# A change to a kernel

A Trainium2 kernel in raw Bass. Each change is traced through the code before it is run; then its result is given, and at the end why.

## The inputs

From the reference program:

~~~python
kernel_name = 'mk_cond_resid_d2_seqx_r2_552d44'
~~~

The reference program's inputs, by name, type and shape:

~~~text
x: float32 [4, 1024, 512]
itok_B_0_15: int32 [4]
itok_B_0_2: int32 [4]
L0_cond_fc1_w: float32 [2048, 512]
L0_cond_fc1_b: float32 [2048]
L0_cond_fc2_w: float32 [384, 2048]
L0_cond_fc2_b: float32 [384]
L0_cond_experts_w: float32 [16, 128, 2048]
L0_cond_experts_b: float32 [16, 128]
L1_cond_W1: float32 [512, 128]
L1_cond_b1: float32 [128]
L1_cond_v: float32 [128]
~~~

## The kernel

This version passes the check below. Parts that the changes do not touch are left out, as marked.

~~~python
import concourse.bass as bass
from concourse import mybir
from contextlib import ExitStack
NB, SEQ, D = 4, 1024, 512
HID, SHARED, PART = 2048, 384, 128
A = 128
P = 128
TT = 512
HC, DC, OC = HID // P, D // P, D // P
CH = SEQ // P
CT = TT // P
NEG = -1.0e30
GROUPS = 4
OUTS = 4
BC = CH // 2
# ... lines 16 to 24 left out
KH = DC // 2
W = KH * P
A11, A12, S3, A22, S1, S2, S4 = range(7)
B11, B21, B22, T1, T2, T3, T4 = range(7)
BLOCKS = 7
P1, P5, P6, P3, P7, P2, P4 = range(7)
W_OF = {P1: A11, P5: S1, P6: S2, P3: S4, P7: S3, P2: A12, P4: A22}
X_OF = {P1: B11, P5: T1, P6: T2, P3: B22, P7: T3, P2: B21, P4: T4}
X_USER = {x: p for p, x in X_OF.items()}
IN_A = (P1, P6, P7, P4)
W_GROUPS = [(0, 1, P1), (4, 7, P3), (1, 2, P2), (2, 4, P4)]
GROUP_OF = {P1: 0, P5: 1, P6: 1, P3: 1, P7: 3, P2: 2, P4: 3}
# ... lines 37 to 49 left out
POST_P = {(0, 2): [("ysum", oc) for oc in range(OC)], (1, 0): [("x1", oc) for oc in range(OC)], (1, 1): [("attn",)],
          (1, 2): [("xn", 0), ("xn", 1)], (2, 0): [("score",), ("xn", 2)], (2, 1): [("xn", 3), ("stats",)],
          (2, 2): [("bc", 0)], (3, 0): [("bc", 1), ("expE",), ("expPW", 0)], (3, 1): [("sums",), ("sums1",)],
          (4, 0): [("expPW", 1)], (4, 1): [("den", 0, CH), ("pool", 0)], (4, 2): [("pool", 1)],
          (5, 0): [("pool", 2), ("pool", 3)], (5, 1): [("pool", 4)], (5, 2): [("pool", 5)], (6, 0): [("pool", 6)],
          (6, 1): [("pool", 7)]}
POST_U = {1: [("ysum", oc) for oc in range(OC)], 2: [("x1", 0)], 3: [("x1", 1)], 4: [("x1", 2)], 5: [("x1", 3)],
          6: [("attn",)], 7: [("xn", 0)], 8: [("xn", 1)], 9: [("xn", 2)], 10: [("xn", 3)], 11: [("score",)]}
# ... lines 58 to 77 stand in the diff
        nonlocal job
        out = []
        for task in tasks:
            out.append((task, job))
# ... lines 82 to 98 left out
JB, JB_TAIL = 2, 8
# ... lines 100 to 102 left out
def bank_of(kind, pos):
    return pos % JB_TAIL if kind == "tail" else (pos if kind == "first" else J0 + pos) % JB
def bank_turn(kind, b, pos):
    if kind == "tail":
        return pos // JB_TAIL + ((J0 + (NB - 1) * J) // JB if pos % JB_TAIL < JB else 0)
    return pos // JB if kind == "first" else b * (J // JB) + ((J0 + pos) // JB - J // JB)
def at(kind, place, task):
    return next(pos for (where, _, _), tasks in BODIES[kind].items() for k, pos in tasks if where == place and k == task)
# ... lines 111 to 115 left out
def build(nc, x, tok_e, tok_t, fc1_w, fc2_w, exp_w, exp_b, W1, biases, out):
# ... lines 117 to 119 left out
    with ctx:
        begins = {}
# ... lines 122 to 137 left out
        hst = sb("hst", [P, HC, TT])
        hs = sb("hs", [P, HSR, 2, TT], f32r)
        x1T = sb("x1T", [P, OC, TT])
        xnh, xnl = sb("xnh", [P, CH, D], f32r), sb("xnl", [P, CH, D], f32r)
        W1h, W1l = sb("W1h", [P, DC, A], f32r), sb("W1l", [P, DC, A], f32r)
        Ph, Pl = sb("Ph", [P, CH, P], f32r), sb("Pl", [P, CH, P], f32r)
        Ws = sb("Ws", [P, CH, P], f32r)
# ... lines 145 to 154 left out
        ty = sb("ty", [P, 1], i32)
# ... lines 156 to 169 left out
        Pf = x1T[:, 0:2, :].rearrange("p a n -> p (a n)")
        Wf = x1T[:, 2:4, :].rearrange("p a n -> p (a n)")
# ... lines 172 to 179 left out
        b12h, b12l = xnl[:, 0:2, :], xnl[:, 2:4, :]
        W1raw = xnlf[:, 0, :]
        xhead = [hst[:, 8 + i, :] for i in range(4)]
# ... lines 183 to 188 stand in the diff
        hp = [hA, hF, jb[0], jb[1]]
        xr_in, xhead_in = [sem(f"xr_in{i}") for i in range(4)], [sem(f"xhead_in{i}") for i in range(4)]
        xres_in = [sem(f"xres_in{i}") for i in range(OC)]
# ... lines 192 to 194 left out
        ex_in, ex_out = sem("ex_in"), [sem(f"ex_out{i}") for i in range(2)]
        bias_in, expb_in, W1_in, type_in = sem("bias_in"), sem("expb_in"), sem("W1_in"), sem("type_in")
        out_put = [sem(f"out_put{i}") for i in range(OUTS)]
        const_done, mask_done = sem("const_done"), sem("mask_done")
# ... lines 199 to 201 left out
        bank_read = [sem(f"bank_read{i}") for i in range(JB_TAIL)]
        fc1_done, fc2_done = sem("fc1_done"), sem("fc2_done")
        snap_done, add_done, gelu_done = sem("snap_done"), sem("add_done"), sem("gelu_done")
        hshi, hslo = sem("hshi"), sem("hslo")
        w1hi, w1lo, w2hi, w2lo = sem("w1hi"), sem("w1lo"), sem("w2hi"), sem("w2lo")
        exhi, exlo = sem("exhi"), sem("exlo")
        w1sum = sem("w1sum")
        W1hi, W1lo = sem("W1hi"), sem("W1lo")
        xsum, hsum, xhi, xlo, xnhi = sem("xsum"), sem("hsum"), sem("xhi"), sem("xlo"), sem("xnhi")
        b12hi, b12lo, plain_in = sem("b12hi"), sem("b12lo"), sem("plain_in")
        ysum, x1hi, x1lo = sem("ysum"), sem("x1hi"), sem("x1lo")
        chain = sem("chain")
        exp_done = sem("exp_done")
        passed = sem("passed")
        Ehi, Elo = sem("Ehi"), sem("Elo")
        PWhi, Plo, Wlo = sem("PWhi"), sem("Plo"), sem("Wlo")
        sumhi = sem("sumhi")
        rd_done, row_sum, xfull_done = sem("rd_done"), sem("row_sum"), sem("xfull_done")
        NCHAIN, DIAG, EF = 10, 2, 4
        def wait(eng, s, value):
            if not (isinstance(value, int) and value <= 0):
                eng.wait_ge(s, value)
        def wait_used(eng, kind, b, pos):
            eng.wait_ge(bank_read[bank_of(kind, pos)], bank_turn(kind, b, pos) + 1)
        def gate(eng, s, value):
            wait(eng, s, value)
            eng.sem_inc(passed, 1)
# ... lines 229 to 233 left out
        def half_of(place, b):
            return (0, b * 2) if place == "u" else (1, b * 2 + (-1))
# ... lines 236 to 243 left out
        def units(b, n, per=1, more=0):
            return b * (UNITS * per) + (n * per + more)
# ... lines 246 to 249 left out
        def batch_of(ap, b):
            return ap[bass.ds(b, 1)]
        block = ctx.enter_context(nc.Block())
        @block.sync
        def _(sp):
# ... lines 255 to 288 left out
            def load_ex(b, k, e):
                gate(sp, exlo, b * 4 + k)
                sp.dma_start(exr.rearrange("p (c n) -> p c n", c=4),
                             batch_of(exp_w, e)[:, :, 4 * k:4 * k + 4, :].rearrange("o p c n -> (o p) c n")
                             ).then_inc(ex_in, 16)
            def put_ex(b, k):
                gate(sp, exlo, b * 4 + (k + 1))
                tiles = slice(4 * (k % 2), 4 * (k % 2) + 4)
                for i, part_ in enumerate((Ph, Pl)):
                    sp.dma_start(batch_of(exs, b + 1)[:, 4 * k:4 * k + 4, :, i, :].rearrange("o c p n -> p (o c) n"),
                                 part_[:, tiles, :].bitcast(f32)).then_inc(ex_out[k % 2], 16)
# ... lines 300 to 311 left out
            def expert_of(b):
                return sp.value_load(batch_of(tok_e, b).rearrange("(o n) -> o n", o=1), min_val=0, max_val=exp_w.shape[0] - 1)
            def first_step(p, e, e1):
# ... lines 315 to 344 left out
                if p == PAIRS - 1:
                    load_x(0, 0, 3)
                    load_x(0, 0, 2)
                    for n in (12, 13):
                        sp.wait_ge(fc2_done, units(0, n, OC, OC))
                        sp.wait_ge(w2_out[n % W2R], 32 * (n // W2R + 1))
                        load_w2(0, n + 4)
                if p > 0:
# ... lines 353 to 369 stand in the diff
                            load_x(b, 0, 0)
# ... lines 371 to 390 stand in the diff
                        tiles, split, total = X_LOADS[u]
                        gate(sp, xlo, splits_of_x(b + 1, split))
                        gate(sp, xsum, sums_of_x(b, total))
                        for j in tiles:
                            load_x(b, 1, j)
                    if u == 12:
                        gate(sp, job_done, job_of(kind, b, at(kind, "u", ("xn", CT - 1))) + 1)
                        for oc in range(OC):
                            load_residual(b, 1, oc)
                    if u == 14:
                        for i in range(2):
                            gate(sp, ex_out[i], b * 64 + 64)
                    gate(sp, fc2_done, units(b, n, OC, OC))
# ... lines 404 to 413 stand in the diff
                e1 = expert_of((b + 1) % NB)
                for p in range(PAIRS):
                    if kind == "first":
                        first_step(p, e, e1)
                    else:
                        loop_step(b, p, e1)
                second_half(kind, b)
            def load_x_head(j, k):
                i, t = X_BLOCK_ROWS[j]
                to, done = (xr, xr_in) if k == 0 else (xhead, xhead_in)
# ... lines 424 to 433 stand in the diff
            load_w1raw(1)
            load_x_head(3, 0)
            load_x_head(3, 1)
            e = expert_of(0)
# ... lines 438 to 440 left out
            for i in range(OUTS):
                sp.wait_ge(out_put[i], 16 * NB * CH // OUTS)
            for i in range(4):
                sp.wait_ge(xr_in[i], 16 * (2 * NB + 1))
# ... lines 445 to 450 stand in the diff
        def _(pool):
            counted = [0]
            def link(ins):
# ... lines 454 to 461 left out
            def sum_w1(p):
                raw = w1raw[p % 2]
                pool.wait_ge(w1raw_in[p % 2], 16 * (p // 2 + 1))
                wait(pool, w1lo, 4 * p - 2 if p > 1 else 0)
                nc.gpsimd.tensor_tensor(wS[:, 0, :], raw[:, 2, :], raw[:, 3, :], ALU.add).then_inc(w1sum, 1)
# ... lines 467 to 518 left out
            def part(kind, b):
# ... lines 520 to 531 left out
                then(nc.gpsimd.tensor_scalar(tyf[:, 3:4], tyf[:, 3:4], -1.0, 1.0, ALU.mult, ALU.add))
                then(nc.gpsimd.tensor_scalar(kt[:, :], KS[:, :], tyf[:, 2:3], None, ALU.mult))
                then(nc.gpsimd.tensor_scalar(TM[:, :], KP[:, :], tyf[:, 1:2], None, ALU.mult))
                then(nc.gpsimd.tensor_tensor(TM[:, :], TM[:, :], kt[:, :], ALU.add))
                then(nc.gpsimd.tensor_scalar(kt[:, :], KC[:, :], tyf[:, 3:4], None, ALU.mult))
# ... lines 537 to 548 stand in the diff
                        for task, pos in LOOP["p", p, k]:
                            if task[0] == "pool":
                                c = task[1]
                                wait_used(pool, kind, b, pos)
                                nc.gpsimd.tensor_tensor(oo[:, c % OUTS, :], oo[:, c % OUTS, :], xnl[:, c, :].bitcast(f32),
                                                        ALU.add).then_inc(row_sum, 1)
            run(pool, part)
        @block.tensor
        def _(pe):
            def three(ps, ah, al, bh, bl, first, last, onto=False):
                nc.tensor.matmul(ps, ah, bh, start=first, stop=False, skip_group_check=onto)
                nc.tensor.matmul(ps, ah, bl, start=False, stop=False, skip_group_check=onto)
                return nc.tensor.matmul(ps, al, bh, start=False, stop=last, skip_group_check=onto)
            def product(kind, b, p, i):
                bank, w, x_, g = hA if i in IN_A else hF, W_OF[i], X_OF[i], GROUP_OF[i]
                if kind == "first":
# ... lines 565 to 571 stand in the diff
                elif i in (P6, P3, P7):
                    pe.wait_ge(snap_done, stage(b, p, {P6: 1, P3: 2, P7: 3}[i]))
                else:
                    pe.wait_ge(add_done, stage(b, p, {P2: 1, P4: 2}[i]))
                for k in range(KH):
# ... lines 577 to 579 left out
                    last = three(bank[:, :], w1c[:, w, 0, cols], w1c[:, w, 1, cols], xch[:, x_, k, :], xcl[:, x_, k, :],
                                 k == 0 and i in (P1, P5, P2), k == KH - 1, i not in (P1, P5, P2))
                last.then_inc(fc1_done, 1)
            def plain_pair():
                for i, (w, x_, m) in enumerate(PLAIN):
                    pe.wait_ge(w1lo, PLAIN_W.index(w) + 1)
                    for k in range(KH):
                        if x_ == B12:
                            pe.wait_ge(b12lo, k + 1)
                        else:
                            pe.wait_ge(xlo, HEAD_SPLITS.index((x_, k)) + 1)
                        xh, xl = (b12h[:, k, :], b12l[:, k, :]) if x_ == B12 else (xch[:, x_, k, :], xcl[:, x_, k, :])
                        cols = slice(k * P, (k + 1) * P)
                        last = three(hp[m][:, :], w1c[:, w, 0, cols], w1c[:, w, 1, cols], xh, xl, i < 4 and k == 0, i >= 4 and k == KH - 1)
                    if i > 0:
                        last.then_inc(fc1_done, 1)
            def fc2(kind, b, n, oc):
                own = n if n >= 0 else UNITS + n
                s, slot, hslot = own % HC, own % W2R, own % HSR
                if oc == 0:
                    pe.wait_ge(hslo, units(b, n, 1, 1))
# ... lines 601 to 605 left out
                        pe.wait_ge(w2_in[slot], w2_turn("loop", b - 1, own) * 32)
                if s == 0:
                    wait(pe, ysum, (b * 2 + own // HC) * OC + (oc + 1 - OC))
# ... lines 609 to 614 stand in the diff
                bank = jb[bank_of(kind, pos)]
                t, T = half_of(place, b)
                wait(pe, bank_read[bank_of(kind, pos)], bank_turn(kind, b, pos))
                if task[0] == "xn":
                    c = task[1]
                    if kind == "first" and c == 0:
                        pe.wait_ge(const_done, 1)
                    pe.wait_ge(ysum, T * OC + OC)
# ... lines 623 to 634 stand in the diff
                        pe.wait_ge(vz_done, 1)
                    for i in range(CT):
                        last = nc.tensor.matmul(bank[0:CH, 0:P], vz[:, t * CT + i, :], th[t][:, i * P:(i + 1) * P],
                                                start=(i == 0), stop=(i == CT - 1))
                elif task[0] == "stats":
# ... lines 640 to 642 left out
                    last = nc.tensor.matmul(bank[:, 2 * CH:2 * CH + 1], rep[:, :, :].rearrange("c g k -> c (g k)"),
                                            F8[:, P:P + 1], start=True, stop=True)
                elif task[0] == "bc":
                    pe.wait_ge(chain, b * NCHAIN)
                    for i in range(CT):
                        c = task[1] * CT + i
                        last = nc.tensor.matmul(bank[:, i * P:(i + 1) * P], ident[0:CH, c:c + 1].to_broadcast([CH, P]),
                                                m8[:, :], start=True, stop=True)
                elif task[0] == "sums":
                    pe.wait_ge(Elo, b)
                    wait_used(pe, kind, b, at(kind, place, ("xn", CT - 1)))
                    for c in range(CH):
                        nc.tensor.matmul(bank[:, :], E4[:, c, :], xnh[:, c, :], start=(c == 0), stop=False)
                        last = nc.tensor.matmul(bank[:, :], E4[:, c, :], xnl[:, c, :], start=False, stop=(c == CH - 1))
                elif task[0] == "sums1":
                    last = nc.tensor.matmul(bank[:, 0:2], E1[:, :, :].rearrange("p g c -> p (g c)"), ones2[:, :],
                                            start=True, stop=True)
                elif task[0] == "den":
                    _, c0, c1 = task
                    pe.wait_ge(Plo, b * 2 + (c1 // BC - 2))
                    pe.wait_ge(Wlo, b * 2 + (c1 // BC - 2))
                    wait_used(pe, kind, b, at(kind, place, ("sums1",)))
                    for c in range(c0, c1):
                        two = bank[:, 2 * c:2 * c + 2]
                        nc.tensor.matmul(two, Ph[:, c, :], ones2[:, :], start=True, stop=False)
                        nc.tensor.matmul(two, Pl[:, c, :], ones2[:, :], start=False, stop=False)
# ... lines 669 to 675 stand in the diff
                def group(i):
                    fc2(kind, b, 2 * p - 2 + i // OC, i % OC)
                def jobs(k):
# ... lines 679 to 699 left out
                jobs(2)
            def part(kind, b):
                if kind == "tail":
# ... lines 703 to 709 stand in the diff
                    step(kind, b, p)
                for u in range(HC):
                    for oc in range(OC):
                        fc2(kind, b, HC - 2 + u, oc)
# ... lines 714 to 717 left out
        def _(act):
            def hi(out_, in_):
                return nc.scalar.activation(out_, in_, ACT.Copy)
            def split_w1(p, g):
                lo_, hi_, i = W_GROUPS[g]
                raw = wS[:, 0:3, :] if g == 1 else w1raw[p % 2][:, lo_:hi_, :]
                if g in (0, 2):
                    act.wait_ge(w1raw_in[p % 2], 16 * (p // 2 + 1))
                else:
                    act.wait_ge(w1sum, 4 * p + (3 if g == 1 else 4) - 4)
                if p > 1:
                    act.wait_ge(fc1_done, products(0, p - 1, i))
                    act.wait_ge(w1_out[g], 16 * (p - 1))
                elif g != 1:
                    act.wait_ge(fc1_done, {0: 2, 2: 6, 3: 7}[g])
                hi(w1c[:, lo_:hi_, 0, :], raw).then_inc(w1hi, 1)
            def split_plain(w):
                act.wait_ge(plain_in if w in (A11, A21) else w1raw_in[0], 16)
                hi(w1c[:, w, 0, :], w1raw[0][:, w, :]).then_inc(w1hi, 1)
            def split_w2(n):
                slot = n % W2R
                act.wait_ge(w2raw_in[n % 4], 32 * (n // 4 + 1))
                if n >= W2R:
                    act.wait_ge(fc2_done, units(0, n - W2R, OC, OC))
                    act.wait_ge(w2_out[slot], 32 * (n // W2R))
                hi(w2c[:, slot, 0, :], w2raw[n % 4]).then_inc(w2hi, 1)
            def snap(kind, b, p, i):
                bank, to, order = {P1: (hA, gb[:, 0, :], 1), P5: (hF, hst[:, 2 * p + 1, :], 2), P6: (hA, hst[:, 2 * p, :], 3)}[i]
# ... lines 746 to 756 left out
            def gelu(b, p, order):
                m = 2 * p + (order in (2, 4))
                tile = {1: hst[:, 2 * p, :], 2: hst[:, 2 * p + 1, :], 3: gb[:, 0, :], 4: gb[:, 1, :]}[order]
                if order < 4:
                    act.wait_ge(add_done, stage(b, p, order))
                else:
                    act.wait_ge(fc1_done, products(b, p, P4))
                    wait(act, hslo, units(b, 2 * p, 1, 0))
                nc.scalar.activation(tile, hA[:, :] if order == 4 else tile, ACT.Gelu, bias=bcol[:, R_FC1 + m:R_FC1 + m + 1]
                                     ).then_inc(gelu_done, 1)
            def gelu_plain(m):
                tile, done = [(gb[:, 0, :], 4), (gb[:, 1, :], 5), (hst[:, 0, :], 6), (hst[:, 1, :], 7)][m]
                act.wait_ge(fc1_done, done)
                nc.scalar.activation(tile, hp[m][:, :], ACT.Gelu, bias=bcol[:, R_FC1 + m % 2:R_FC1 + m % 2 + 1]
                                     ).then_inc(gelu_done, 1)
# ... lines 772 to 782 left out
            def task_part(kind, b, place, task, pos):
                t, T = half_of(place, b)
                bank = jb[bank_of(kind, pos)]
                if task[0] in ("xn", "attn", "sums", "sums1"):
                    act.wait_ge(job_done, job_of(kind, b, pos) + 1)
                if task[0] == "xc":
# ... lines 789 to 791 left out
                    else:
                        act.wait_ge(xsum, sums_of_x(b, 4 * k + X_SUMS.index(x_)))
                    act.wait_ge(fc1_done, products(b, PAIRS - 1, X_USER[x_]))
                    hi(xch[:, x_, k, :], xr[X_TILE[x_]]).then_inc(xhi, 1)
                elif task[0] == "ex":
                    k = task[1]
                    act.wait_ge(ex_in, b * 64 + 16 * (k + 1))
                    if k == 0:
                        act.wait_ge(xlo, splits_of_x(b, NX - 1))
                    wait(act, ex_out[k % 2], b * 64 + 32 * (k // 2))
                    hi(Ph[:, 4 * (k % 2):4 * (k % 2) + 4, :].rearrange("p c n -> p (c n)"), exr).then_inc(exhi, 1)
                elif task[0] == "W1":
                    act.wait_ge(W1_in, 16)
                    hi(W1h[:, :, :].rearrange("p c a -> p (c a)"), W1raw).then_inc(W1hi, 1)
                elif task[0] == "x1":
                    oc = task[1]
                    act.wait_ge(ysum, T * OC + (oc + 1))
                    if oc == 0 and kind == "first":
# ... lines 810 to 818 stand in the diff
                    nc.scalar.activation(th[t], bank[:, :], ACT.Tanh, bias=bcol[:, R_B1:R_B1 + 1]
                                         ).then_inc(bank_read[bank_of(kind, pos)], 1)
                elif task[0] == "expE":
# ... lines 822 to 841 stand in the diff
                        task_part(kind, b, "p", task, pos)
                if kind == "first" and p == 0:
                    return
                early = kind == "first" and p == 1
                snap(kind, b, p, P1)
# ... lines 847 to 856 left out
                if early:
                    split_head(T4, 0)
                    split_head(T4, 1)
                    split_h(b, 1)
                    split_w2(1)
# ... lines 862 to 877 stand in the diff
                    split_w1(p + 1, 3)
                tasks(2)
# ... lines 880 to 886 stand in the diff
                for u in range(HC):
                    split_h(b, HC + u)
                    for task, pos in BODIES[kind]["u", u, 0]:
                        task_part(kind, b, "u", task, pos)
            def split_head(x_, k):
                src, landed = (xr, xr_in) if k == 0 else (xhead, xhead_in)
                if x_ in (B11, B21, B22):
                    act.wait_ge(landed[X_TILE[x_]], 16)
                else:
                    act.wait_ge(hsum, X_SUMS.index(x_) * KH + k + 1)
                hi(xch[:, x_, k, :], src[X_TILE[x_]]).then_inc(xhi, 1)
            def split_b12(k):
# ... lines 899 to 906 stand in the diff
            split_b12(1)
            split_plain(A12)
            split_head(B21, 0)
            split_head(B21, 1)
# ... lines 911 to 913 left out
            split_head(T1, 0)
            split_head(T1, 1)
            split_w1(1, 0)
            split_w1(1, 1)
# ... lines 918 to 926 stand in the diff
            run(act, part)
        @block.vector
        def _(dve):
            def lo(out_, in_, hi_):
                return nc.vector.tensor_tensor(out_, in_, hi_.bitcast(f32), ALU.subtract)
            def task_part(kind, b, place, task, pos):
                t, T = half_of(place, b)
                bk = bank_of(kind, pos)
                bank, used = jb[bk], bank_read[bk]
# ... lines 936 to 939 left out
                elif task[0] == "xc":
                    k, x_ = task[1] // BLOCKS, X_SPLITS[task[1] % BLOCKS]
                    dve.wait_ge(xhi, splits_of_x(b + 1, task[1]))
                    lo(xcl[:, x_, k, :], xr[X_TILE[x_]], xch[:, x_, k, :]).then_inc(xlo, 1)
                elif task[0] == "ex":
                    k = task[1]
                    dve.wait_ge(exhi, b * 4 + (k + 1))
                    tiles = slice(4 * (k % 2), 4 * (k % 2) + 4)
                    lo(Pl[:, tiles, :].rearrange("p c n -> p (c n)"), exr, Ph[:, tiles, :].rearrange("p c n -> p (c n)")
                       ).then_inc(exlo, 1)
                elif task[0] == "W1":
                    dve.wait_ge(W1hi, 1)
                    lo(W1l[:, :, :].rearrange("p c a -> p (c a)"), W1raw, W1h[:, :, :].rearrange("p c a -> p (c a)")
                       ).then_inc(W1lo, 1)
# ... lines 954 to 958 left out
                elif task[0] == "ysum":
                    oc = task[1]
                    bias = (bcol[:, R_FC2 + oc:R_FC2 + oc + 1] if oc < OC - 1 else
                            bcol[:, bass.ds(b + (R_EXP + (0 if place == "u" else -1)), 1)])
                    if kind == "first":
                        dve.wait_ge(expb_in, 16 * NB)
                    dve.wait_ge(xres_in[oc], T * 16 + 16)
                    done = (HC - 2) * OC + 2 * oc + 2 if kind == "tail" else (HC - 1) * OC + oc + 1
                    dve.wait_ge(fc2_done, T * (HC * OC) + done)
                    nc.vector.scalar_tensor_tensor(x1T[:, oc, :], yb[oc][:, :], bias, x1T[:, oc, :],
                                                   ALU.add, ALU.add).then_inc(ysum, 1)
                elif task[0] == "x1":
                    oc = task[1]
# ... lines 972 to 978 stand in the diff
                    lo(xnl[:, c, :], bank[:, :], xnh[:, c, :]).then_inc(used, 1)
                elif task[0] == "score":
                    if t == 0:
                        nc.vector.tensor_copy(s8a[:, :], bank[0:CH, 0:P]).then_inc(used, 1)
                    else:
                        nc.vector.tensor_tensor(s8[:, :], bank[0:CH, 0:P], s8a[:, :], ALU.add).then_inc(used, 1)
                        wait_used(dve, kind, b, pos)
                        maxima(b)
                elif task[0] == "stats":
                    nc.vector.tensor_copy(st[:, :], bank[:, 0:2 * CH + 1]).then_inc(used, 1)
                    dve.wait_ge(mask_done, b)
                    wait_used(dve, kind, b, pos)
                    row_maxima(b)
                elif task[0] == "bc":
# ... lines 993 to 996 left out
                    half = slice(task[1] * TT, (task[1] + 1) * TT)
# ... lines 998 to 1002 left out
                elif task[0] == "expE":
# ... lines 1004 to 1006 left out
                    for gr in range(GROUPS - 1):
                        last = nc.vector.tensor_copy(diagonal[:, 32 * gr:32 * gr + (CH - 1) * (P + 1) + 1:P + 1], Ef[:, :])
# ... lines 1009 to 1014 left out
                elif task[0] == "expPW":
                    h = task[1]
                    half, cs = slice(h * TT, (h + 1) * TT), slice(h * BC, (h + 1) * BC)
                    dve.wait_ge(PWhi, b * 4 + (2 * h - 3))
                    lo(Pl[:, cs, :].rearrange("p c n -> p (c n)"), Pf[:, half], Ph[:, cs, :].rearrange("p c n -> p (c n)")
                       ).then_inc(Plo, 1)
                    dve.wait_ge(PWhi, b * 4 + (2 * h - 2))
                    third = Ws[64:96, cs, :].rearrange("p c n -> p (c n)")
                    lo(third, Wf[64:96, half], third).then_inc(Wlo, 1)
                elif task[0] == "sums":
                    dve.wait_ge(sumhi, b * 2 - 1)
                    lo(Bs[32:64, :], bank[32:64, :], Bs[32:64, :]).then_inc(used, 1)
                elif task[0] == "sums1":
                    dve.wait_ge(sumhi, b * 2)
                    lo(B1s[32:64, :], bank[32:64, 0:2], B1s[32:64, :]).then_inc(used, 1)
                elif task[0] == "den":
                    cs = slice(task[1], task[2])
                    nc.vector.tensor_tensor(rd[:, cs], bank[:, 2 * task[1]:2 * task[2]].rearrange("p (c k) -> p c k", k=2)[:, :, 0],
                                            TM[:, CNT][:, cs], ALU.mult).then_inc(used, 1)
                    wait_used(dve, kind, b, pos)
                    nc.vector.reciprocal(rd[:, cs], rd[:, cs]).then_inc(rd_done, 1)
                elif task[0] == "pool":
                    c = task[1]
                    if c >= OUTS and kind != "tail":
                        dve.wait_ge(out_put[c % OUTS], b * (16 * CH // OUTS) + 16 * (c // OUTS - CH // OUTS))
# ... lines 1040 to 1046 stand in the diff
                    nc.vector.scalar_tensor_tensor(oo[:, c % OUTS, :], bank[:, :], rd[:, c:c + 1], xnh[:, c, :].bitcast(f32),
                                                   ALU.mult, ALU.add).then_inc(used, 1)
            def sum_of_x(b, k, x_):
                to, a, c = {T1: (0, 1, 0), T3: (1, 3, 1), T2: (3, 3, 0), T4: (2, 2, 3)}[x_]
# ... lines 1051 to 1053 left out
                if split_before is not None:
                    dve.wait_ge(xlo, splits_of_x(b + 1, k * BLOCKS + X_SPLITS.index(split_before)))
                wait(dve, xsum, sums_of_x(b, 4 * k + X_SUMS.index(x_) - 1))
# ... lines 1057 to 1075 left out
            def split_w1(p, g):
                lo_, hi_, _ = W_GROUPS[g]
                raw = wS[:, 0:3, :] if g == 1 else w1raw[p % 2][:, lo_:hi_, :]
                dve.wait_ge(w1hi, 4 * p + g + 1)
                lo(w1c[:, lo_:hi_, 1, :], raw, w1c[:, lo_:hi_, 0, :]).then_inc(w1lo, 1)
            def split_w2(n):
                slot = n % W2R
                dve.wait_ge(w2hi, n + 1)
                lo(w2c[:, slot, 1, :], w2raw[n % 4], w2c[:, slot, 0, :]).then_inc(w2lo, 1)
            def add(b, p, order):
                tile, bank, i = {1: (hst[:, 2 * p, :], hF, P3), 2: (hst[:, 2 * p + 1, :], hA, P7), 3: (gb[:, 0, :], hF, P2)}[order]
                dve.wait_ge(fc1_done, products(b, p, i))
                dve.wait_ge(snap_done, stage(b, p, 3))
                nc.vector.tensor_tensor(tile, bank[:, :], tile, ALU.add).then_inc(add_done, 1)
            def split_h(b, n):
                s = n % HC
                tile = gb[:, s % 2, :] if n < HC else hst[:, s, :]
                dve.wait_ge(hshi, units(b, n, 1, 1))
                lo(hs[:, n % HSR, 1, :], tile, hs[:, n % HSR, 0, :]).then_inc(hslo, 1)
            def step(kind, b, p):
# ... lines 1096 to 1100 left out
                if kind == "first" and p == 1:
                    add(b, p, 1)
                    split_head(T4, 0)
                    split_head(T4, 1)
                    add(b, p, 2)
                    split_h(b, 1)
# ... lines 1107 to 1126 stand in the diff
                    split_w1(p + 1, 2)
                    split_w1(p + 1, 3)
                tasks(2)
# ... lines 1130 to 1136 stand in the diff
                for u in range(HC):
                    split_h(b, HC + u)
                    for task, pos in BODIES[kind]["u", u, 0]:
                        task_part(kind, b, "u", task, pos)
            def split_plain(w):
                dve.wait_ge(w1hi, PLAIN_W.index(w) + 1)
                lo(w1c[:, w, 1, :], w1raw[0][:, w, :], w1c[:, w, 0, :]).then_inc(w1lo, 1)
            def split_head(x_, k):
                src = xr if k == 0 else xhead
                dve.wait_ge(xhi, HEAD_SPLITS.index((x_, k)) + 1)
                lo(xcl[:, x_, k, :], src[X_TILE[x_]], xch[:, x_, k, :]).then_inc(xlo, 1)
            def split_b12(k):
                dve.wait_ge(b12hi, k + 1)
                lo(b12l[:, k, :], (xr if k == 0 else xhead)[1], b12h[:, k, :]).then_inc(b12lo, 1)
            def sum_head(x_, k):
# ... lines 1152 to 1156 left out
                if split_before is None:
                    dve.wait_ge(b12lo, k + 1)
                else:
# ... lines 1160 to 1167 stand in the diff
            split_b12(1)
            sum_head(T1, 0)
            sum_head(T1, 1)
# ... lines 1171 to 1220 left out
~~~

## The check

Each version is built for the chip and then run in the instruction-level simulator with its race detector on. The run must end, and the outputs must be finite and agree with the reference within bounds. A version can fail by a data race, a semaphore race, a deadlock, NaN or inf, wrong values, a read of memory that it has not written, or a refusal by the build. The simulator fills memory that was never written with NaN and refuses most reads of bytes that still belong to an earlier tile.

## Change 1, to the kernel above

~~~diff
--- before.py
+++ after.py
@@ -58,20 +58,22 @@
 PREP_U = {0: [("xc", 0), ("xs", 0)], 2: [("xc", 1), ("xs", 1)], 3: [("xc", 2)], 4: [("xc", 3), ("xs", 2)],
           5: [("xc", 4), ("xc", 5)], 6: [("xs", 3)], 7: [("xc", 6)], 8: [("xc", 7), ("xs", 4)], 9: [("xc", 8), ("xs", 5)],
           10: [("xc", 9)], 11: [("xc", 10), ("xs", 6)], 12: [("xc", 11), ("xc", 12)], 13: [("xs", 7)], 14: [("xc", 13)]}
-EX_P = [(0, 0), (0, 1), (1, 1), (1, 2)]
+EX_P = [(0, 1), (1, 0), (1, 2), (2, 1)]
 EX_FIRST = [(2, 1), (3, 1), (4, 1), (5, 1)]
 FIRST_P = {(6, 0): [("W1",)]}
 X_LOADS = {5: ((0, 1), 3, 2), 7: ((3,), 4, 3), 8: ((2,), 6, 3)}
 TAIL_ORDER = [("ysum", oc) for oc in range(OC)] + [("x1", oc) for oc in range(OC)] + [
-    ("attn",), ("xn", 0), ("score",), ("xn", 1), ("xn", 2), ("stats",), ("xn", 3), ("expE",), ("bc", 0), ("bc", 1),
+    ("xn", 0), ("xn", 1), ("attn",), ("xn", 2), ("xn", 3), ("score",), ("stats",), ("expE",), ("bc", 0), ("bc", 1),
     ("expPW", 0), ("expPW", 1), ("sums",), ("sums1",), ("den", 0, BC)] + [("pool", c) for c in range(BC)] + [
     ("den", BC, CH)] + [("pool", c) for c in range(BC, CH)]
 TAIL_ACT = [("x1", oc) for oc in range(OC)] + [
-    ("attn",), ("xn", 0), ("xn", 1), ("xn", 2), ("expE",), ("xn", 3), ("expPW", 0), ("expPW", 1), ("sums",), ("sums1",)]
+    ("xn", 0), ("xn", 1), ("attn",), ("xn", 2), ("xn", 3), ("full", 0), ("full", 1), ("expE",), ("full", 2), ("full", 3),
+    ("exp", 0), ("PW", 0), ("exp", 1), ("sums",), ("sums1",), ("PW", 1)]
 TAIL_DVE = [("ysum", 0), ("ysum", 1), ("x1", 0), ("ysum", 2), ("x1", 1), ("ysum", 3), ("x1", 2), ("x1", 3), ("xn", 0),
-            ("score",), ("stats",), ("xn", 1), ("expE",), ("xn", 2), ("xn", 3), ("bc", 0), ("bc", 1),
-            ("expPW", 0), ("expPW", 1), ("sums",), ("sums1",), ("den", 0, BC)] + [("pool", c) for c in range(BC)] + [
+            ("xn", 1), ("score",), ("xn", 2), ("stats",), ("expE",), ("xn", 3), ("bc", 0), ("bc", 1),
+            ("expPW", 0), ("sums",), ("sums1",), ("expPW", 1), ("den", 0, BC)] + [("pool", c) for c in range(BC)] + [
             ("den", BC, CH)] + [("pool", c) for c in range(BC, CH)]
+FULL_BEFORE = {("bc", 1): 1, ("sums",): 2, ("sums1",): 3, ("pool", 0): 4}
 def body(kind):
     rows, job = {}, 0
     def numbered(tasks):
@@ -183,6 +185,8 @@
         xfull, last_rows = hst[:, 0:CH, :], hst[:, CH:2 * CH, :]
         th = [gb[:, 0, :], exth[:, 1, :]]
         x1h, x1l = [xnh[:, :CT, :], xnh[:, CT:, :]], [xnl[:, :CT, :], xnl[:, CT:, :]]
+        x1e = nc.alloc_sbuf_tensor_at("x1e", [P, 2, OC, TT], f32r, offset=begins["hst"] + CH * TT * 4)
+        x1he, x1le = x1e[:, 0, :, :], x1e[:, 1, :, :]
         yb = [pb(f"y{i}") for i in range(OC)]
         hA, hF = pb("hA"), pb("hF")
         jb = [pb(f"j{i}") for i in range(JB)] + [hA, hF] + yb
@@ -353,17 +357,22 @@
                     put_w1(p + 1, 2)
                     put_w1(p + 1, 3)
             def loop_step(b, p, e1):
-                if p == 0:
-                    load_ex(b, 0, e1)
                 load_w1(b, p, 0)
                 if p == PAIRS - 1:
                     for oc in range(OC):
                         gate(sp, out_put[oc], b * (16 * CH // OUTS))
                         load_residual(b, 0, oc)
+                def next_ex(k):
+                    if (p, k) in EX_P:
+                        i = EX_P.index((p, k))
+                        put_ex(b, i)
+                        if i < 3:
+                            load_ex(b, i + 1, e1)
                 for k in range(3):
                     put_rows("loop", b, LOOP["p", p, k])
                     if k == 0:
                         load_w1(b, p, 1)
+                        next_ex(0)
                         gate(sp, fc2_done, units(b, 2 * p - 2, OC, OC))
                         load_w2(b, 2 * p + 2)
                         if p == PAIRS - 1:
@@ -371,20 +380,19 @@
                             load_x(b, 0, 1)
                     elif k == 1:
                         load_w1(b, p, 2)
+                        next_ex(1)
                         load_w1(b, p, 3)
                         gate(sp, fc2_done, units(b, 2 * p - 1, OC, OC))
                         load_w2(b, 2 * p + 3)
                         if p == PAIRS - 1:
                             load_x(b, 0, 3)
                             load_x(b, 0, 2)
-                    if (p, k) in EX_P:
-                        i = EX_P.index((p, k))
-                        put_ex(b, i)
-                        if i < 3:
-                            load_ex(b, i + 1, e1)
+                next_ex(2)
                 if p == PAIRS - 2:
                     gate(sp, job_done, job_of("loop", b, at("loop", "p", ("pool", CH - 1))) + 1)
             def second_half(kind, b):
+                gate(sp, mask_done, b)
+                sp.dma_start(ty[:, :], batch_of(tok_t, b).rearrange("(o n) -> o n", o=1).to_broadcast([P, 1])).then_inc(type_in, 16)
                 for u in range(HC):
                     n = 14 + u
                     if u in X_LOADS:
@@ -404,10 +412,8 @@
                     if kind == "first" and n + 4 - HC < HC:
                         sp.wait_ge(w2_out[n % W2R], 32 * ((n + 4 - HC) // W2R + 1))
                     load_w2(b + (n + 4) // UNITS, (n + 4) % UNITS)
+                load_ex(b + 1, 0, expert_of((b + 2) % NB))
             def part(kind, b):
-                if kind != "first":
-                    sp.dma_start(ty[:, :], batch_of(tok_t, b - 1).rearrange("(o n) -> o n", o=1).to_broadcast([P, 1])
-                                 ).then_inc(type_in, 16)
                 if kind == "tail":
                     put_rows(kind, b, TAIL["p", 0, 0])
                     return
@@ -424,10 +430,11 @@
                 sp.dma_start(to[j], x_rows(0, i * KH + k, t)).then_inc(done[j], 16)
             def load_plain(m):
                 sp.dma_start(w1raw[0][:, m:m + 3:2, :], fc1_w[:, 0:2, m * W:(m + 1) * W]).then_inc(w1raw_in[0] if m else plain_in, 16)
+            load_x_head(0, 0)
             load_plain(0)
-            for j in (0, 1):
-                load_x_head(j, 0)
-                load_x_head(j, 1)
+            load_x_head(0, 1)
+            load_x_head(1, 0)
+            load_x_head(1, 1)
             load_plain(1)
             load_x_head(2, 0)
             load_x_head(2, 1)
@@ -445,6 +452,7 @@
                 sp.wait_ge(w1_in[i], 16 * ((NB - 1) * PAIRS + 1))
             for i in range(2):
                 sp.wait_ge(ex_out[i], 64 * NB)
+            sp.wait_ge(ex_in, 16 * (4 * NB + 1))
             for i in range(2):
                 sp.wait_ge(w2_in[i], 32 * (HC // W2R + 1 + UNITS // W2R * (NB - 1)))
         @block.gpsimd
@@ -537,12 +545,6 @@
                 then(nc.gpsimd.tensor_tensor(TM[:, :], TM[:, :], kt[:, :], ALU.add))
                 nc.gpsimd.tensor_tensor(TM[:, :], TM[:, :], K0[:, :], ALU.add).then_inc(mask_done, 1)
                 if kind == "tail":
-                    pool.wait_ge(hslo, units(NB - 1, HC + CH))
-                    for c in range(CH):
-                        if c >= CT:
-                            wait_used(pool, kind, b, at(kind, "p", ("xn", c % CT)))
-                        nc.gpsimd.tensor_tensor(xfull[:, c, :], xnh[:, c, :].bitcast(f32), xnl[:, c, :].bitcast(f32),
-                                                ALU.add).then_inc(xfull_done, 1)
                     return
                 for p in range(PAIRS):
                     for k in range(3):
@@ -565,7 +567,9 @@
                     pe.wait_ge(w1lo, 4 * p + g + 1)
                 else:
                     pe.wait_ge(w1_in[g], b * (16 * PAIRS) + 16 * (p + 1 - PAIRS))
-                if i == P1:
+                if kind == "first" and p == 1 and i in (P1, P5):
+                    pe.wait_ge(gelu_done, 1 if i == P1 else 2)
+                elif i == P1:
                     wait(pe, gelu_done, steps(b, p, 4, 0))
                 elif i == P5:
                     wait(pe, add_done, stage(b, p, 0))
@@ -609,6 +613,23 @@
                 w = slice(oc * P, (oc + 1) * P)
                 three(yb[oc][:, :], w2c[:, slot, 0, w], w2c[:, slot, 1, w], hs[:, hslot, 0, :], hs[:, hslot, 1, :],
                       s == 0, s == HC - 1).then_inc(fc2_done, 1)
+            def attn(kind, b, place, tiles, pos):
+                t, T = half_of(place, b)
+                bank = jb[bank_of(kind, pos)]
+                xh, xl = (x1he, x1le) if kind == "tail" else (x1h[t], x1l[t])
+                if kind == "first":
+                    pe.wait_ge(W1lo, 1)
+                for dc in tiles:
+                    pe.wait_ge(x1hi, T * OC + (dc + 1))
+                    nc.tensor.matmul(bank[:, :], W1h[:, dc, :], xh[:, dc, :], start=dc == 0, stop=False)
+                    nc.tensor.matmul(bank[:, :], W1l[:, dc, :], xh[:, dc, :], start=False, stop=False)
+                    pe.wait_ge(x1lo, T * OC + (dc + 1))
+                    last = nc.tensor.matmul(bank[:, :], W1h[:, dc, :], xl[:, dc, :], start=False, stop=dc == DC - 1)
+                return last
+            def own_chunk(kind, b, c, pos):
+                wait(pe, bank_read[bank_of(kind, pos)], bank_turn(kind, b, pos))
+                pe.wait_ge(Plo, b * 2 + (c // BC - 1))
+                three(jb[bank_of(kind, pos)][:, :], Ph[:, c, :], Pl[:, c, :], xnh[:, c, :], xnl[:, c, :], True, False)
             def job(kind, b, place, task, pos):
                 if task[0] not in BANK:
                     return
@@ -623,12 +644,7 @@
                     for i in range(OC):
                         last = nc.tensor.transpose(bank[:, i * P:(i + 1) * P], x1T[:, i, c * P:(c + 1) * P], ident[:, :])
                 elif task[0] == "attn":
-                    if kind == "first":
-                        pe.wait_ge(W1lo, 1)
-                    for dc in range(DC):
-                        pe.wait_ge(x1lo, T * OC + (dc + 1))
-                        last = three(bank[:, :], W1h[:, dc, :], W1l[:, dc, :], x1h[t][:, dc, :], x1l[t][:, dc, :],
-                                     dc == 0, dc == DC - 1)
+                    last = attn(kind, b, place, range(DC) if kind != "tail" else [DC - 1], pos)
                 elif task[0] == "score":
                     wait_used(pe, kind, b, at(kind, place, ("attn",)))
                     if kind == "first":
@@ -669,7 +685,8 @@
                         last = nc.tensor.matmul(two, Ws[:, c, :], B1s[:, :], start=False, stop=True)
                 elif task[0] == "pool":
                     c = task[1]
-                    three(bank[:, :], Ph[:, c, :], Pl[:, c, :], xnh[:, c, :], xnl[:, c, :], True, False)
+                    if kind != "tail":
+                        own_chunk(kind, b, c, pos)
                     last = nc.tensor.matmul(bank[:, :], Ws[:, c, :], Bs[:, :], start=False, stop=True)
                 last.then_inc(job_done, 1)
             def step(kind, b, p):
@@ -703,7 +720,15 @@
                     for oc in range(OC):
                         for n in (-2, -1):
                             fc2(kind, b, n, oc)
+                    attn(kind, b, "p", range(DC - 1), at(kind, "p", ("attn",)))
                     for task, pos in TAIL["p", 0, 0]:
+                        if task in FULL_BEFORE:
+                            pe.wait_ge(xfull_done, FULL_BEFORE[task])
+                        if task[0] == "den":
+                            for c in range(task[1], task[2]):
+                                if ("pool", c) in FULL_BEFORE:
+                                    pe.wait_ge(xfull_done, FULL_BEFORE["pool", c])
+                                own_chunk(kind, b, c, at(kind, "p", ("pool", c)))
                         job(kind, b, "p", task, pos)
                     return
                 for p in range(PAIRS):
@@ -810,9 +835,18 @@
                         act.wait_ge(w2lo, HC)
                     if oc == 0 and kind == "loop" and place == "u":
                         wait_used(act, kind, b, at(kind, "p", ("pool", CH - 1)))
-                    hi(x1h[t][:, oc, :], x1T[:, oc, :]).then_inc(x1hi, 1)
+                    if oc == 0 and kind == "tail":
+                        act.wait_ge(hslo, units(b, 0))
+                    hi((x1he if kind == "tail" else x1h[t])[:, oc, :], x1T[:, oc, :]).then_inc(x1hi, 1)
                 elif task[0] == "xn":
-                    hi(xnh[:, t * CT + task[1], :], bank[:, :]).then_inc(xnhi, 1)
+                    last = hi(xnh[:, t * CT + task[1], :], bank[:, :])
+                    if place == "u":
+                        act.wait_ge(hslo, units(b, HC + task[1], 1, 1))
+                        last = hi(xfull[:, task[1], :], bank[:, :])
+                    last.then_inc(xnhi, 1)
+                elif task[0] == "full":
+                    hi(xfull[:, t * CT + task[1], :], jb[bank_of(kind, at(kind, "p", ("xn", task[1])))][:, :]
+                       ).then_inc(xfull_done, 1)
                 elif task[0] == "attn":
                     if t == 0:
                         act.wait_ge(hslo, units(b, HC - 2, 1, 1))
@@ -822,20 +856,28 @@
                     act.wait_ge(chain, b * NCHAIN + (EF - NCHAIN))
                     nc.scalar.activation(Ef[:, :], Ef[:, :], ACT.Exp).then_inc(exp_done, 1)
                 elif task[0] == "expPW":
-                    h = task[1]
-                    wait_used(act, kind, b, at(kind, place, ("bc", h)))
-                    half, cs = slice(h * TT, (h + 1) * TT), slice(h * BC, (h + 1) * BC)
-                    for tile in (Pf, Wf):
-                        nc.scalar.activation(tile[:, half], tile[:, half], ACT.Exp).then_inc(exp_done, 1)
-                    act.wait_ge(ex_out[h], b * 64 if kind == "tail" else b * 64 + 64)
-                    act.wait_ge(exlo, b * 4 if kind == "tail" else b * 4 + 4)
-                    for i, (part_, full) in enumerate(((Ph, Pf), (Ws, Wf))):
-                        act.wait_ge(exp_done, b * 5 + (2 * h + i - 3))
-                        hi(part_[:, cs, :].rearrange("p c n -> p (c n)"), full[:, half]).then_inc(PWhi, 1)
+                    exp_PW(kind, b, place, task[1])
+                    split_PW(kind, b, task[1])
+                elif task[0] == "exp":
+                    exp_PW(kind, b, place, task[1])
+                elif task[0] == "PW":
+                    split_PW(kind, b, task[1])
                 elif task[0] == "sums":
                     hi(Bs[:, :], bank[:, :]).then_inc(sumhi, 1)
                 elif task[0] == "sums1":
                     hi(B1s[:, :], bank[:, 0:2]).then_inc(sumhi, 1)
+            def exp_PW(kind, b, place, h):
+                half = slice(h * TT, (h + 1) * TT)
+                wait_used(act, kind, b, at(kind, place, ("bc", h)))
+                for tile in (Pf, Wf):
+                    nc.scalar.activation(tile[:, half], tile[:, half], ACT.Exp).then_inc(exp_done, 1)
+            def split_PW(kind, b, h):
+                half, cs = slice(h * TT, (h + 1) * TT), slice(h * BC, (h + 1) * BC)
+                act.wait_ge(ex_out[h], b * 64 if kind == "tail" else b * 64 + 64)
+                act.wait_ge(exlo, b * 4 if kind == "tail" else b * 4 + 4)
+                for i, (part_, full) in enumerate(((Ph, Pf), (Ws, Wf))):
+                    act.wait_ge(exp_done, b * 5 + (2 * h + i - 3))
+                    hi(part_[:, cs, :].rearrange("p c n -> p (c n)"), full[:, half]).then_inc(PWhi, 1)
             def step(kind, b, p):
                 def tasks(k):
                     for task, pos in BODIES[kind]["p", p, k]:
@@ -862,16 +904,15 @@
                     split_w1(p + 1, 0)
                     split_w2(2 * p)
                 tasks(0)
-                if kind == "first":
-                    split_w1(p + 1, 1)
                 gelu(b, p, 1)
                 gelu(b, p, 2)
                 if kind == "first":
+                    split_w1(p + 1, 1)
                     split_w2(2 * p + 1)
                 tasks(1)
                 gelu(b, p, 3)
+                gelu(b, p, 4)
                 split_h(b, 2 * p)
-                gelu(b, p, 4)
                 split_h(b, 2 * p + 1)
                 if kind == "first":
                     split_w1(p + 1, 2)
@@ -880,7 +921,7 @@
             def part(kind, b):
                 if kind == "tail":
                     for task in TAIL_ACT:
-                        task_part(kind, b, "p", task, at("tail", "p", task))
+                        task_part(kind, b, "p", task, at(kind, "p", task) if task[0] not in ("full", "exp", "PW") else 0)
                     return
                 for p in range(PAIRS):
                     step(kind, b, p)
@@ -899,8 +940,8 @@
                 src, landed = (xr, xr_in) if k == 0 else (xhead, xhead_in)
                 act.wait_ge(landed[1], 16)
                 hi(b12h[:, k, :], src[1]).then_inc(b12hi, 1)
+            split_head(B11, 0)
             split_plain(A11)
-            split_head(B11, 0)
             split_head(B11, 1)
             split_plain(A21)
             split_b12(0)
@@ -918,9 +959,9 @@
             act.wait_ge(bias_in, 16)
             gelu_plain(0)
             split_w2(0)
+            gelu_plain(1)
             split_head(T2, 0)
             split_head(T2, 1)
-            gelu_plain(1)
             split_h(0, 0, 1)
             gelu_plain(2)
             gelu_plain(3)
@@ -972,7 +1013,8 @@
                     dve.wait_ge(x1hi, T * OC + (oc + 1))
                     if oc == 0 and kind == "loop" and place == "u":
                         dve.wait_ge(row_sum, b * CH)
-                    lo(x1l[t][:, oc, :], x1T[:, oc, :], x1h[t][:, oc, :]).then_inc(x1lo, 1)
+                    xh, xl = (x1he, x1le) if kind == "tail" else (x1h[t], x1l[t])
+                    lo(xl[:, oc, :], x1T[:, oc, :], xh[:, oc, :]).then_inc(x1lo, 1)
                 elif task[0] == "xn":
                     c = t * CT + task[1]
                     dve.wait_ge(xnhi, T * CT + (task[1] + 1))
@@ -1040,7 +1082,8 @@
                     if c == 0 or kind == "tail" and c == BC:
                         dve.wait_ge(rd_done, b + c // BC)
                     if kind == "tail":
-                        dve.wait_ge(xfull_done, c + 1)
+                        if c == 0:
+                            dve.wait_ge(xfull_done, CT)
                         nc.vector.scalar_tensor_tensor(last_rows[:, c, :], bank[:, :], rd[:, c:c + 1], xfull[:, c, :],
                                                        ALU.mult, ALU.add).then_inc(used, 1)
                         return
@@ -1107,20 +1150,18 @@
                     split_w2(1)
                     split_w1(p + 1, 0)
                     split_w2(2 * p)
-                    split_w1(p + 1, 1)
                 else:
                     if kind == "first":
                         split_w1(p + 1, 0)
                         split_w2(2 * p)
                     tasks(0)
                     add(b, p, 1)
-                    if kind == "first":
-                        split_w1(p + 1, 1)
                     add(b, p, 2)
-                if kind == "first":
-                    split_w2(2 * p + 1)
                 tasks(1)
                 add(b, p, 3)
+                if kind == "first":
+                    split_w1(p + 1, 1)
+                    split_w2(2 * p + 1)
                 split_h(b, 2 * p)
                 split_h(b, 2 * p + 1)
                 if kind == "first":
@@ -1130,7 +1171,7 @@
             def part(kind, b):
                 if kind == "tail":
                     for task in TAIL_DVE:
-                        task_part(kind, b, "p", task, at("tail", "p", task))
+                        task_part(kind, b, "p", task, at(kind, "p", task))
                     return
                 for p in range(PAIRS):
                     step(kind, b, p)
@@ -1160,8 +1201,8 @@
                     dve.wait_ge(xlo, HEAD_SPLITS.index((split_before, k)) + 1)
                 wait(dve, hsum, X_SUMS.index(x_) * KH + k)
                 nc.vector.tensor_tensor(src[to], src[a], src[c], ALU.subtract).then_inc(hsum, 1)
+            split_head(B11, 0)
             split_plain(A11)
-            split_head(B11, 0)
             split_head(B11, 1)
             split_plain(A21)
             split_b12(0)
~~~

### Trace

**Step 1. The hunks in order.**
- Tables: `EX_P` moves the four expert splits. `TAIL_ORDER`, `TAIL_ACT` and `TAIL_DVE` are reordered. New tasks `full`, `exp`, `PW` appear, with `FULL_BEFORE`.
- Memory: `x1e`, f32r, is placed over `hst` at `CH * TT * 4`.
- sync: `next_ex` replaces the trailing put. The `ty` load and the first `load_ex` move into `second_half`. The prelude loads are reordered, and a final wait on `ex_in` is added.
- gpsimd: the tail's `xfull` sums go away.
- tensor: first-batch P1/P5 waits, `attn`, `own_chunk` and an early tail `attn`.
- scalar: `xn` in "u" also writes `xfull`, `full` reads `xn` banks, `expPW` is split, and the order of gelu, `split_w1` and heads changes.
- vector: `x1e` operands, one `xfull_done` wait, and later `split_w1`/`split_w2`.

**Step 2. `x1e` bounds and users.** `hst` is 16*512*4 = 32768 bytes per partition. `x1e` starts at 16384 and is 2*4*512*4 = 16384 long, so it ends exactly with `hst` and covers rows 8 to 15, which are `last_rows`. Is a row still being read when ACT writes it? `act.wait_ge(hslo, units(b, 0))` at b=4 asks for every split of four batches, since each body makes 16+16. PE reads `hs`, not `hst`. Later DVE writes `last_rows[:, c, :]` after a pool job; PE matmuls complete in program order (the Trainium skill's TensorE page), and `attn` precedes the pools. Ordered.

**Step 3. `xfull` rows 0 to 3.** In "u", `hi(xfull[:, task[1], :], bank)` overwrites `hst[c]`. Its reader is `split_h(HC + c)` at u=c, and the wait is `hslo >= b*32 + 16 + c + 1`. For c=0 the task sits at u=7; for c=3 at u=10. The splits ran at u=0 and u=3, so it neither hangs nor races. `xnhi` moves to the second copy, so DVE reads the bank after both ACT reads, and ACT is strict FIFO. The next body's `snap` rewrites these rows on ACT itself. After b=3 the rows survive for the tail.

**Step 4. Tail banks.** Taking ysum, x1, expE and expPW as bankless (the `BANK` table is not printed), positions are xn0=0, xn1=1, attn=2, xn2=3, xn3=4, score=5, stats=6, bc0=7, bc1=8, sums=9, sums1=10, den=11, pool0..3=12..15, den=16, pool4..7=17..20. Modulo 8: bc1 takes xn0's bank, sums xn1's, den xn2's, pool0 xn3's. `FULL_BEFORE` gives bc1:1, sums:2, sums1:3 (before den in PE order) and pool0:4, tested before `own_chunk`. Each overwrite follows its `full`.

**Step 5. Early tail `attn`.** It writes bank 2, `hA`, with no `bank_read` wait. `bank_turn("tail",b,2)` is 0, so position 2 had none before either. The last reader of `hA` is gelu 4, and PE has since waited on `hslo` for later units. Between the parts PE writes banks 0 and 1 only, so the zero region of `hA` is undisturbed. The start flag is set once, at dc=0. `xn` may now precede `attn` because the tail operand is `x1e`, not `xnh[4:]`.

**Step 6. `own_chunk` and den.** For c<4 it waits `Plo >= 2b-1`, given by `expPW 0`; for c>=4, `2b`. Bank turns: pool0 needs xn3 read; pool4 (bank 1) needs sums read; pool6 (bank 3) needs den0 read; pool7 (bank 4) needs pool0 read, whose job is issued before den1. Each open group has its own bank. `Bs` is ready through den's `wait_used` on sums1.

**Step 7. Does the tail hang?** ACT runs exp0, PW0, exp1, sums, sums1, PW1. exp1 needs bc1, read by DVE before `expPW 0`. DVE's sums needs `sumhi` from ACT sums, after exp1. `exp_done` thresholds are 5b-3, 5b-2, 5b-1, 5b, in the order made. Score needs attn's tanh, which precedes xn2 on ACT. It moves.

**Step 8. `full` against DVE `xn`.** Both read one PSUM bank. Is ACT `full` ordered after DVE's `lo(xnl..., bank)`? full0 and full1 follow ACT xn3, which waits on a PE job only, so nothing printed orders them behind DVE xn0 and xn1. full2 follows ACT's chain wait, which appears to cover DVE stats, after xn2. full3 can run while DVE does expE then xn3. The PSUM page says two engines reading one bank and quadrant collide, reads included. These are reads only, so no bytes conflict; whether the checker counts read pairs is not shown. This stays open as the main risk.

**Step 9. Expert staging.** Part b once loaded expert (b+1)%NB at p=0. Now part b-1 ends with `load_ex(b, 0, expert_of((b+1) % NB))`, the same chunk. `gate(exlo, 4b)` frees `exr`. The last trip adds one load, hence `16 * (4 * NB + 1)` = 272. (1,0) puts chunk 1 after ACT and DVE pass that place; units through 3 are loaded by then, so PE is not starved. All puts issue by (2,1), before expPW at (3,0). Where `exr` lives is left out.

**Step 10. `ty`.** second_half(b) waits `mask_done >= b`, then loads batch b. The count stays NB. gpsimd's read of the previous type precedes that mask. For b=0 there is no wait and no earlier reader. Closed.

**Step 11. First-batch P1/P5.** P1 writes `hA`, read by `gelu_plain(0)`, gelu 1; P5 writes `hF`, read by `gelu_plain(1)`, gelu 2. The waits are 1 and 2, and ACT issues them in that order. `gelu_plain(1)` now precedes T2's split, but it needs only fc1_done 5 from `plain_pair`, which uses no T2.

**Step 12. Later DVE splits.** ACT and DVE keep w1 order 0,1,2,3 and w2 order. DVE add 3 needs P2, whose weights were split a step earlier. gelu 4 before `split_h(2p)` needs `hslo` of units below 2p only. Whether sync blocks on `put_w1` before an expert load that tasks(1) needs lies in omitted lines of `first_step`.

**Step 13. Head order.** B11's first half moves ahead of A11 on both engines; the counters for heads and plain weights are separate. Closed.

**Step 14. Weighing.** No missing ordering on written bytes was found. A read-read bank conflict of `full` with DVE `lo` is possible, and a hang through `first_step` is less likely. The riskiest new write is `xfull` in "u", closed by `act.wait_ge(hslo, units(b, HC + task[1], 1, 1))`. The forecast is a pass, with a bank conflict as the runner-up.

Verdict before the run: it passes the check (chance of passing: 64 in 100).

### Result

The version failed with a data race.

~~~text
PsumBankConflict: PSUM bank conflict (core 0): Activation READ(j0) and the earlier DVE READ(j0) both use PSUM bank 6, partitions 0-31, and nothing orders them: the earlier instruction is DVE instruction #632 and engine Activation is only synchronized with DVE instructions through #631.
Prior Instruction I-6675 : DVE TensorTensor wait:S[xnhi]>=29 out=[dt.float32r@xnl_set+2048:[[4096, 128], [1, 512]]] in=[dt.float32@j0_set:[[512, 128], [1, 512]], dt.float32@xnh_set+2048:[[4096, 128], [1, 512]]] op=AluOpType.subtract  update:S[bank_read0]++1
Current Instruction I-5575 : ACT Activation out=[dt.float32@hst_set+2048:[[8192, 128], [1, 512]]] in=[dt.float32@j0_set:[[512, 128], [1, 512]], 0, 1, 0] func=ActivationFunctionType.Copy  update:S[xfull_done]++1
~~~

## Trying a fix

Step 8 found this pair. ACT `full` 0 (I-5575) reads j0 unordered against DVE `xn` 0 (I-6675, DVE #632), whose `bank_read0` increment ACT does not await before it; its knowledge stops at #631. Every `full` needs its own tile's DVE read first, so the wait belongs in that branch.

~~~diff
--- before.py
+++ after.py
@@ -846,4 +846,5 @@
                     last.then_inc(xnhi, 1)
                 elif task[0] == "full":
+                    wait_used(act, kind, b, at(kind, "p", ("xn", task[1])))
                     hi(xfull[:, t * CT + task[1], :], jb[bank_of(kind, at(kind, "p", ("xn", task[1])))][:, :]
                        ).then_inc(xfull_done, 1)
~~~

Each `full` now follows DVE's last read of its bank, covering `full` 0 to 3. No cycle appears: DVE `xn` 3 needs ACT `xn` 3 and ACT `expE`, both ahead of `full` 3, and no `xn` needs a `full`. `FULL_BEFORE` and the bank turns order later `bank_read` increments after the counted ones. The remaining risk is another tail fault hidden behind this one, in the early `attn`, `own_chunk` or left-out lines. Chance of passing: 84 in 100.

The patched version failed with a data race.

~~~text
RaceCondition: Single-core race (core 0)
WRITE(Ws) without proper synchronization with prior op WRITE(exth_51) that updates ex_in to 272, but this WRITE only waited on ex_in >= 256. The prior op is SDMA packets on HWDGE queue of SP (qSPDynamicHW) engines 0,1,2,3,4,5,6,7,8,9,10,11,12,13,14,15 (#579 on engine 0).
Prior Instruction I-1249 :  SP DMACopy out=[dt.float32@exth_51_set:[[1024, 128], [1, 512]], R64[SP_bcreg0_lo:SP_bcreg0_hi]] in=[dt.float32@in_experts_w_set:R[SP_tmp_1247][[2048, 128], [1, 512]], R64[SP_bcreg0_lo:SP_bcreg0_hi]] queue=qSPDynamicHW mode=Copy oob_is_err=True cce_op=AluOpType.bypass single_packet=False ant_dge_precooked=True  update:S[ex_in]+=16
Current Instruction I-5593 : ACT Activation wait:S[exp_done]>=18 out=[dt.float32r@Ws_set:[[1024, 128], [1, 512]]] in=[dt.float32@x1T_set+1024:[[2048, 128], [1, 512]], 0, 1, 0] func=ActivationFunctionType.Copy  update:S[PWhi]++1
~~~

### A second try, on top of the first

The first fault is gone: `full` no longer appears, and the change's second fault shows. The prior op, I-1249, is SP's load into `exth_51`, taking `ex_in` to 272: the change's `load_ex(b + 1, 0, ...)` at the end of `second_half`. Four batches of four loads make 256; the last trip adds a seventeenth, unread. I-5593 is `split_PW` for h=0 and `Ws`, since 5*4-2 is the 18 in `exp_done`. The pair implies that `exr` shares bytes with the first half of `Ws`; the aliasing lines are left out. In the tail `exlo >= 16` covers sixteen splits, hence 256, but no split follows the last load. SP's own final wait does not hold ACT. ACT needs `ex_in >= b * 64 + 16`; in `split_PW` the wait precedes the `Ws` writes and keeps the looped prefetch.

~~~diff
--- before.py
+++ after.py
@@ -877,4 +877,6 @@
                 act.wait_ge(ex_out[h], b * 64 if kind == "tail" else b * 64 + 64)
                 act.wait_ge(exlo, b * 4 if kind == "tail" else b * 4 + 4)
+                if kind == "tail":
+                    act.wait_ge(ex_in, b * 64 + 16)
                 for i, (part_, full) in enumerate(((Ph, Pf), (Ws, Wf))):
                     act.wait_ge(exp_done, b * 5 + (2 * h + i - 3))
~~~

At b=4 the wait is 272, exactly the total, so the whole seventeenth load lands before ACT writes `Ws`. SP issues that load before its tail part, gated only on `exlo >= 16`, which the last expert splits supply, so no cycle forms. Loop batches keep their order through `exlo`. What remains is a later tail fault in `own_chunk`, `sums` or the pools, whose printed waits and bank turns appear complete. Chance of passing: 86 in 100.

The patched version passed the check.

The run confirms that both waits together pass; on a chip the patched version was not run. The patch cures both races. It also holds the tail's `Ph` split and its second half, though the race named `Ws`. Leaving out the unread seventeenth load, with SP's final wait on `ex_in` lowered to 256, would also remove the second race; that was not run. "gated only on `exlo >= 16`" is false: SP issues it behind the gates of `second_half`, such as `fc2_done`. That `exr` shares bytes with `Ws` is read from the second message.

## Why change 1 failed

The deciding rule is on the Trainium skill's PSUM page: two engines on one bank and quadrant collide, reads against reads included. The check enforces it. Before the change Pool formed `xfull` from SBUF, so ACT read each bank once, ahead of DVE.

A chip is exposed too: ScalarE and VectorE reads that overlap raise `PSUM_COLLISION` and mostly return wrong data. How often these two would overlap is not run.

The second fault has its own rule: a wait on a semaphore covers the transfers that it counts, those that the counted work itself waited for, and earlier writes on the same queue by the SDMA engines whose increments it counts; the seventeenth load was none of these. A load that nothing reads still writes its bytes and needs an order before their next writer. Before the change each batch's four loads were all split, so the `exlo` wait in the tail covered every one.

The trace in hindsight. Step 8 reached the first cause: "nothing printed orders them behind DVE xn0 and xn1". It then discounted the pair because "whether the checker counts read pairs is not shown". The page cited in that same step lists ScalarE read with VectorE read as raising the error on 20 of 20 executes. Step 14 turned this into "No missing ordering on written bytes", the wrong test for PSUM, and forecast a pass. Following the `x1lo` wait in `attn` to its last increment would have shown that ACT's knowledge of DVE stops one instruction short.

Step 9 counted the extra load to 272 but did not ask what orders it in the tail. There the failing version's `split_PW` waits on `ex_out`, `exlo` and `exp_done`, none of which the seventeenth load touches. The step noted that "Where `exr` lives is left out", which left a question about every later writer open. Step 14's "No missing ordering on written bytes" was false here as well.

The hang through `first_step` that step 14 called less likely did not occur: the patched version ran to the end. The bank positions of step 4 recount correctly.

To carry over. When a change adds a second read of a PSUM bank on another engine, look for a wait that orders the two engines' reads, in either direction, and trace it to the exact instruction it reaches. Two reads of one bank and quadrant by different engines need an order just as a write does. When a prefetch runs one trip past the last use, ask which wait covers that last transfer before its bytes are written or read again.
